# A change to a kernel

A Trainium2 kernel in raw Bass. Each change is traced through the code before it is run; then its result is given, and at the end why.

## The inputs

From the reference program:

~~~python
kernel_name = 'mk_recurrent_d2_jaxref_r8_93f330'
~~~

The reference program's inputs, by name, type and shape:

~~~text
L0_attn_x: float32 [32, 256, 128]
L0_attn_ln1_g: float32 [2, 128]
L0_attn_ln1_b: float32 [2, 128]
L0_attn_ln2_g: float32 [2, 128]
L0_attn_ln2_b: float32 [2, 128]
L0_attn_wq: float32 [2, 128, 128]
L0_attn_bq: float32 [2, 128]
L0_attn_wk: float32 [2, 128, 128]
L0_attn_bk: float32 [2, 128]
L0_attn_wv: float32 [2, 128, 128]
L0_attn_bv: float32 [2, 128]
L0_attn_wo: float32 [2, 128, 128]
L0_attn_w1: float32 [2, 128, 512]
L0_attn_b1: float32 [2, 512]
L0_attn_w2: float32 [2, 512, 128]
L0_ffn_router_w: float32 [64, 128]
L0_ffn_w_gate: float32 [64, 128, 96]
L0_ffn_w_up: float32 [64, 128, 96]
L0_ffn_w_down: float32 [64, 96, 128]
L0_ffn_ws_gate_up: float32 [128, 192]
L0_ffn_ws_down: float32 [96, 128]
L1_attn_Wq: float32 [128, 128]
L1_attn_bq: float32 [128]
L1_attn_Wk: float32 [2, 128, 128]
L1_attn_bk: float32 [2, 128]
L1_attn_Wv: float32 [2, 128, 128]
L1_attn_bv: float32 [2, 128]
L1_attn_Wo: float32 [128, 128]
L1_attn_bo: float32 [128]
L1_attn_ln_g: float32 [128]
L1_attn_ln_b: float32 [128]
L1_ffn_gate_w: float32 [128, 32]
L1_ffn_shared_gate_w: float32 [128, 256]
L1_ffn_shared_up_w: float32 [128, 256]
L1_ffn_shared_down_w: float32 [256, 128]
L1_ffn_routed_gate_w: float32 [32, 128, 256]
L1_ffn_routed_up_w: float32 [32, 128, 256]
L1_ffn_routed_down_w: float32 [32, 256, 128]
~~~

## The kernel

This version passes the check below. Parts that the changes do not touch are left out, as marked.

~~~python
from contextlib import ExitStack
import concourse.bass as bass
from concourse import mybir
F32 = mybir.dt.float32
BF16 = mybir.dt.bfloat16
I32 = mybir.dt.int32
U32 = mybir.dt.uint32
ALU = mybir.AluOpType
ACT = mybir.ActivationFunctionType
X_AXIS = mybir.AxisListType.X
P = 128
C = 128
# ... lines 13 to 16 left out
TPU = S // P
HALF = B // 2
HT = NT // 2
DEPTH = 2
HEADS = 2
DH = C // HEADS
FC = 4
E0, CAP, F0 = 64, 64, 96
# ... lines 25 to 28 left out
EPT = E0 // HALF
# ... lines 30 to 42 left out
def mixed_layers(nc, x, w0, cols, rows, rot, cst, ws, wsd, we0, wd0, w1, we1, out):
# ... lines 44 to 50 left out
    with ctx:
# ... lines 52 to 99 left out
        def fronts(n):
            if n < 0:
                return [0]
            if n < HALF - 1:
                return [p for p in (2 * n + 1, 2 * n + 2) if p < HALF]
            return [n + 1] if n + 1 < FR else []
        def fronts_through(n):
            return sum(len(fronts(m)) for m in range(-1, n + 1))
# ... lines 108 to 111 left out
        R_STEPS = HALF // 2 + 1
        def by_tile(ap):
            return ap.rearrange("p (t c) -> p t c", t=TPU)
        pb = [ps[:, n, :] for n in range(8)]
# ... lines 116 to 140 left out
        z1 = [z[:, :, :, :].rearrange("p g t c -> p (g t) c"), early([P, 2 * TPU, C])]
# ... lines 142 to 154 left out
        root, less = (early([P, HALF, 2 * TPU]) for _ in range(2))
# ... lines 156 to 158 left out
        hs = early([P, 2 * TPU, F0])
        hsT = early([F0, 2 * TPU * P])
# ... lines 161 to 177 left out
        EP = EPT // 2
# ... lines 179 to 186 left out
        N_W = P // 16
        N_Z = SORTED_TILES // HALF
        PICK = 9
        KEYS = PICK + 5
        def layers():
            s = sems("layer", ["stats1", "xn", "z1", "zT1", "xl1", "rstd1", "qk", "qk_sb", "v", "v_sb", "scores", "mx", "probs",
# ... lines 193 to 205 left out
            with nc.Block() as block:
                @block.sync
                def _(sp):
# ... lines 209 to 212 left out
                    def rows_out(n):
                        for p in fronts(n):
# ... lines 215 to 219 left out
                            if p + FRONT_ROOM < HALF:
                                sp.wait_ge(s["z1"], p + 1)
                                load_x(p + FRONT_ROOM)
                    def weights_out(n):
                        sp.wait_ge(s["wrow"], n + 1)
                        for k, p in enumerate(routed(n)):
# ... lines 226 to 253 left out
                    for n in range(HALF):
                        if 0 < n <= R_STEPS:
# ... lines 256 to 261 left out
                        if n == PICK:
# ... lines 263 to 275 left out
                def _(pool):
                    def front(n, k, p):
                        pool.wait_ge(s["stats1"], p + 1)
                        pool.tensor_tensor(ve1[:, k, 0, :], mv1[:, k, :, 1], EPS4[:, :], ALU.add)
                        pool.tensor_scalar(ve1[:, k, 1, :], mv1[:, k, :, 1], 1.0 + EPS, EPS * EPS, ALU.mult, ALU.add)
                        pool.tensor_scalar(nm1[:, k, :], mv1[:, k, :, 0], -1.0, None, ALU.mult)
                        pool.drain()
# ... lines 283 to 288 stand in the diff
                        last.then_inc(s["z1"], 1)
                        for t in range(2 * TPU):
                            last = pool.tensor_scalar(x_tile(p, t // TPU, t % TPU), xin[:, p % FRONT_ROOM, t, :],
# ... lines 292 to 295 left out
                        pool.tensor_tensor(root[:, p, :], rt1[:, k, :], rs1[:, k, 0, :], ALU.mult)
                        pool.drain()
                        pool.tensor_scalar(less[:, p, :], root[:, p, :], -1.0, None, ALU.mult).then_inc(s["root"], 1)
# ... lines 299 to 331 left out
                    def gathers(i):
# ... lines 333 to 340 left out
                        for j in range(EP):
                            at = EP * i + j
                            pool.indirect_dma_start(out=xe[i % 2][:, j, :], out_offset=None, in_=xw[:, :],
                                                    in_offset=bass.IndirectOffsetOnAxis(ap=gidx[:, at:at + 1], axis=0),
                                                    bounds_check=TOK - 1).then_inc(rows_in[j], 16)
                    def scatter(i, n):
                        half = slice(n % 2 * CAP, (n % 2 + 1) * CAP)
                        at = EPT * i + n
# ... lines 349 to 355 left out
                        pool.indirect_dma_start(out=ffn0[:, :],
                                                out_offset=bass.IndirectOffsetOnAxis(ap=sidx[:, at:at + 1], axis=0),
# ... lines 358 to 382 left out
                    for n in range(HALF):
                        if 0 < n <= R_STEPS:
                            token_weights(n - 1)
                        for k, f in enumerate(fronts(n)):
                            if f < HALF:
                                front(n, k, f)
                            else:
                                front_late(f)
                        if n == PICK:
# ... lines 392 to 399 left out
                    for f in fronts(HALF):
# ... lines 401 to 405 left out
                def _(pe):
                    def turn1(f, k):
                        pe.wait_ge(s["z1"], f + 1)
                        for t in range(2 * TPU):
                            last = pe.transpose(pb[6 + k][:, t * P:(t + 1) * P], z1[k][:, t, :], ident)
                        last.then_inc(s["zT1"], 1)
                    def logits(f, k):
                        pe.wait_ge(s["xl1"], f + 1)
                        for t in range(2 * TPU):
                            last = pe.matmul(pb[6][:, (2 * TPU * k + t) * E0:(2 * TPU * k + t + 1) * E0],
                                             ring[:, f % RING, t * P:(t + 1) * P], WS[:, 0:E0], start=True, stop=True)
                        last.then_inc(s["logits"], 1)
                    def token_words(n):
                        pe.wait_ge(s["key"], n + 1)
                        pairs = len(routed(n))
                        for k in range(pairs):
                            for g in range(2):
                                for t in range(TPU):
                                    at = ((g * pairs + k) * TPU + t) * N_W
                                    last = pe.matmul(pb[7][0:E0, at:at + N_W], kk[:, k, TPU * g + t, :], SUM[:, :],
# ... lines 426 to 437 left out
                    def expert_hidden(i):
                        pe.wait_ge(s["xeT"], i + 1)
                        pe.wait_ge(wg_in, 16 * (i + 1))
                        for j in range(EP):
                            for h in range(2):
                                half = slice(h * CAP, (h + 1) * CAP)
                                last = pe.matmul(pb[6][half, j * 2 * F0:(j + 1) * 2 * F0], xeT[:, j, half],
                                                 wg[:, 2 * j + h, :], start=True, stop=True)
                        last.then_inc(s["eg"], 1)
                    def expert_turn(i):
                        pe.wait_ge(s["eh"], i + 1)
                        for j in range(EP):
                            last = pe.transpose(pb[7][0:F0, j * P:(j + 1) * P], he[:, j, :], ident)
# ... lines 451 to 460 left out
                    def shared_hidden(n, g):
                        for t in range(TPU):
                            last = pe.matmul(pb[6 + g][:, t * 2 * F0:(t + 1) * 2 * F0],
                                             ring[:, n % RING, (TPU * g + t) * P:(TPU * g + t + 1) * P],
# ... lines 465 to 471 stand in the diff
                    def shared_down(n):
                        pe.wait_ge(s["hsT"], n + 1)
                        for t in range(2 * TPU):
                            last = pe.matmul(pb[4][:, t * C:(t + 1) * C], hsT[:, t * P:(t + 1) * P], WSD[:, :],
# ... lines 476 to 479 left out
                    def queries(n, g):
                        for j in range(2):
                            last = pe.matmul(pb[4 + g][:, j * S:(j + 1) * S], attention_weights(n)[j],
                                             ring[:, n % RING, g * S:(g + 1) * S], start=True, stop=True)
                        last.then_inc(s["qk"], 1)
# ... lines 485 to 489 left out
                    def turn2(p, g):
                        pe.wait_ge(s["z2"], 2 * p + g + 1)
                        for t in range(TPU):
                            last = pe.transpose(pb[6][:, g * S + t * P:g * S + (t + 1) * P], z2[:, g, t, :], ident)
                        last.then_inc(s["zT2"], 1)
                    def hidden(p, g, halves=(0, 1)):
                        for half in halves:
                            if half == 0:
                                pe.wait_ge(s["xl2"], 2 * p + g + 1)
                            for f in (2 * half, 2 * half + 1):
                                last = pe.matmul(pb[2 * g + half][:, f % 2 * S:(f % 2 + 1) * S],
                                                 W0[:, p // HALF, 512 + f * P:512 + (f + 1) * P], zT2[:, g, :],
                                                 start=True, stop=True)
                            last.then_inc(s["hid"], 1)
                    def hidden_out(p, g, halves=(0, 1)):
# ... lines 505 to 513 left out
                    def scores(n, g):
# ... lines 515 to 517 left out
                        for t in range(TPU):
                            for h in range(HEADS):
# ... lines 520 to 522 left out
                        last.then_inc(s["scores"], 1)
                    def prob_turn(n, g, heads=(0, 1)):
                        for h in heads:
                            pe.wait_ge(s["probs"], HEADS * (2 * n + g) + h + 1)
                            for t in range(TPU):
                                for k in range(TPU):
                                    last = pe.transpose(pb[2 * g + h][:, k * S + t * P:k * S + (t + 1) * P],
                                                        pr[:, g, h, t, k * P:(k + 1) * P], ident)
                            last.then_inc(s["pT"], 1)
                    def attention(n, g):
                        pe.wait_ge(s["v_sb"], n + 1)
                        pe.wait_ge(s["pT_sb"], HEADS * (2 * n + g) + HEADS)
                        for k in range(TPU):
                            for h in range(HEADS):
                                d = slice(h * DH, (h + 1) * DH)
                                last = pe.matmul(pb[2 * g][d, 0:S], v[:, g, k, d], pT[:, g, h, k, :],
                                                 start=(k == 0), stop=(k == TPU - 1))
                        last.then_inc(s["pv"], 1)
                    def project(n, g):
                        pe.wait_ge(s["attT"], 2 * n + g + 1)
                        for t in range(TPU):
                            for h in range(HEADS):
                                d = slice(h * DH, (h + 1) * DH)
                                last = pe.matmul(pb[2 * g + h][:, (1 - h) * S + t * C:(1 - h) * S + (t + 1) * C],
                                                 attT[d, g, t * P:(t + 1) * P], attention_weights(n)[3][d, :],
# ... lines 548 to 558 stand in the diff
                            pe.wait_ge(s["folded"], 3)
# ... lines 560 to 605 stand in the diff
                            pe.wait_ge(s["firsts"], 1)
                            for h in range(2):
                                last = pe.matmul(pb[6][h * CAP:(h + 1) * CAP, 0:E0], lst[:, :], ident[0:E0, 0:E0],
                                                 start=True, stop=True)
                            last.then_inc(s["turned"], 1)
                    def step_late(n):
                        att, p, i = n < FR, n - 1, n - HALF
                        if att:
                            pe.wait_ge(s["xl1"], n + 1)
                            pe.wait_ge(s["xout"], 2 * n - 3)
                            if i == 0:
                                pe.wait_ge(s["ff"], n)
                            queries(n, 0)
                            pe.wait_ge(s["xout"], 2 * n - 2)
                            queries(n, 1)
                        turn2(p, 0)
# ... lines 622 to 625 left out
                        hidden(p, 0, [0])
                        turn2(p, 1)
                        hidden(p, 0, [1])
                        hidden(p, 1, [0])
                        if att:
                            expert_rows(i)
                        hidden(p, 1, [1])
                        if att:
                            scores(n, 0)
                            expert_hidden(i)
                            scores(n, 1)
                        hidden_out(p, 0, [0])
                        if att:
                            prob_turn(n, 0, [0])
                        hidden_out(p, 1, [0])
                        if att:
                            prob_turn(n, 0, [1])
                            prob_turn(n, 1, [0])
                        hidden_out(p, 0, [1])
                        if att:
                            prob_turn(n, 1, [1])
                            attention(n, 0)
                            attention(n, 1)
                            project(n, 0)
                        hidden_out(p, 1, [1])
                        if att:
                            pe.wait_ge(s["eh"], i + 1)
                            for k, f in enumerate(fronts(n)):
                                turn1(f, k)
                            expert_turn(i)
                            project(n, 1)
                            expert_down(i)
                    pe.wait_ge(ld_first, 32)
                    turn1(0, 0)
                    pe.wait_ge(ld_fold, 48)
                    pe.wait_ge(s["consts"], 1)
                    pe.matmul(pb[1][:, 0:E0 + 2 * F0], mean_of[:, :], WS[:, :], start=True, stop=True)
                    shifts(0, 0)
                    pe.wait_ge(s["folded"], 1)
                    logits(0, 0)
# ... lines 666 to 671 left out
                def _(act):
                    def front(f, k):
                        act.wait_ge(s["zT1"], f + 1)
                        act.activation(ring[:, f % RING, :], pb[6 + k], ACT.Identity, bias=one[:, 0:1]).then_inc(s["xl1"], 1)
                    def logits(n):
                        pairs = [f for f in fronts(n) if f < HALF]
                        if not pairs:
                            return
                        act.wait_ge(s["logits"], pairs[-1] + 1)
                        if n >= 0:
                            act.wait_ge(s["key"], n + 1)
                        act.activation(lg[:, 0:len(pairs), :, :].rearrange("p k t e -> p (k t e)"),
                                       pb[6][:, 0:len(pairs) * 2 * TPU * E0], ACT.Copy).then_inc(s["lg"], len(pairs))
# ... lines 685 to 691 left out
                    def token_exps(n, k):
# ... lines 693 to 695 left out
                                act.wait_ge(s["wrow"], n)
                        if k < len(routed(n)):
                            for t in range(2 * TPU):
# ... lines 699 to 712 stand in the diff
                    def shared_rows(n):
                        act.wait_ge(s["down"], n + 1)
                        if n:
# ... lines 716 to 721 left out
                    def expert_gates(i):
                        act.wait_ge(s["eg"], i + 1)
                        act.activation(he[:, :, :], pb[6][:, 0:EP * 2 * F0]
                                       .rearrange("p (j f) -> p j f", j=EP)[:, :, 0:F0], ACT.Silu)\
                           .then_inc(s["es"], 1)
                    def expert_turned(i):
                        act.wait_ge(s["ehTp"], i + 1)
                        act.activation(heT[:, :, :].rearrange("p j c -> p (j c)"), pb[7][0:F0, 0:EP * P], ACT.Copy)\
                           .then_inc(s["ehT"], 1)
                    def expert_out(i):
# ... lines 732 to 734 left out
                        for n in range(EPT):
                            half = slice(n % 2 * CAP, (n % 2 + 1) * CAP)
                            at = EPT * i + C + n
                            last = act.activation(ye[half, n // 2, :], pb[7][half, n // 2 * C:(n // 2 + 1) * C],
                                                  ACT.Identity, scale=xe[i % 2][half, n // 2, at:at + 1])
# ... lines 740 to 744 left out
                    def hidden(p, g, half):
                        act.wait_ge(s["hid"], 2 * (2 * p + g) + half + 1)
                        for f in (2 * half, 2 * half + 1):
                            act.activation(hT[:, g, f, :], pb[2 * g + half][:, f % 2 * S:(f % 2 + 1) * S],
                                           ACT.Silu, bias=BHS[:, p // HALF, f:f + 1], scale=GELU).then_inc(s["hT"], 1)
                    def affine2(p, g):
                        act.wait_ge(s["zT2"], 2 * p + g + 1)
                        act.activation(zT2[:, g, :], pb[6][:, g * S:(g + 1) * S], ACT.Identity, bias=col(p // HALF, B2),
                                       scale=col(p // HALF, G2)).then_inc(s["xl2"], 1)
                    def probs(n, g):
                        act.wait_ge(s["mx"], 2 * n + g + 1)
                        for h in range(HEADS):
                            for t in range(TPU):
                                last = act.activation(pr[:, g, h, t, :], pb[2 * g + h][:, t * S:(t + 1) * S], ACT.Exp,
                                                      bias=nmx[:, g, h * TPU + t:h * TPU + t + 1],
# ... lines 760 to 785 stand in the diff
                            token_words(n)
                    def step_late(n):
                        att, p, i = n < FR, n - 1, n - HALF
                        affine2(p, 0)
                        affine2(p, 1)
                        hidden(p, 0, 0)
                        hidden(p, 0, 1)
                        hidden(p, 1, 0)
                        if att:
                            expert_rows(i)
                        hidden(p, 1, 1)
                        if att:
                            probs(n, 0)
                            probs(n, 1)
# ... lines 800 to 802 left out
                            for k, f in enumerate(fronts(n)):
                                front(f, k)
# ... lines 805 to 810 left out
                    front(0, 0)
                    logits(-1)
# ... lines 813 to 817 left out
                def _(dve):
                    def stats(n, src):
                        for k, f in enumerate(fronts(n)):
# ... lines 821 to 825 left out
                        for k, f in enumerate(fronts(n)):
# ... lines 827 to 829 left out
                    def rows_of(f, t):
                        return xin[:, f % FRONT_ROOM, t, :] if f < HALF else x_tile(f - HALF, t // TPU, t % TPU)
                    def z1_late(f):
                        dve.wait_ge(s["rstd1"], f - HALF + 1)
                        for t in range(2 * TPU):
                            last = dve.tensor_scalar(z1[0][:, t, :], rows_of(f, t), mv1[:, 0, t, 0:1],
                                                     rs1[:, 0, 0, t:t + 1], ALU.subtract, ALU.mult)
                        last.then_inc(s["z1"], 1)
# ... lines 838 to 846 left out
                    def best(n):
# ... lines 848 to 850 left out
                        dve.wait_ge(s["root"], routed_through(n))
# ... lines 852 to 857 left out
                    def chosen(n, m):
# ... lines 859 to 867 left out
                    def weighed(n):
# ... lines 869 to 871 left out
                                                 ALU.is_lt, ALU.mult)
                        dve.drain()
                        dve.tensor_reduce(sw[:, 0:k, :].rearrange("p k t -> p (k t)"),
# ... lines 875 to 887 stand in the diff
                        dve.scalar_tensor_tensor(work, words, 0.0, CST[0:E0, C_WORD:C_WORD + TOK // 16], ALU.is_gt, ALU.mult)
                        dve.drain()
                        dve.scalar_tensor_tensor(work, work, float(2 ** 24), words, ALU.subtract, ALU.add)
# ... lines 891 to 924 left out
                    def joined(above, scale):
# ... lines 926 to 934 left out
                        if scale > 1:
                            dve.scalar_tensor_tensor(dst, dst, float(scale), part[:, :, :], ALU.mult, ALU.add)
                            dve.drain()
                    def search(n, k):
                        at = 4 * (n - PICK) + k
                        if at == 0:
                            word_values()
                        elif 1 <= at <= 8:
                            first_words(at - 1, at)
                        elif at == 9:
                            cut(4, True)
                        elif at == 10:
                            joined(3.0, 16)
                        elif 11 <= at <= 14:
                            first_parts(2 * (at - 11), 2 * (at - 11) + 2)
                        elif at == 15:
                            cut(1, False)
                        elif at == 16:
                            joined(4.0, 1)
                        elif 17 <= at <= 20:
                            first_parts(2 * (at - 17), 2 * (at - 17) + 2)
                        elif at == 21:
                            dve.tensor_copy(em[:, :], CST[0:CAP, C_ONE:C_ONE + E0]).then_inc(s["firsts"], 1)
                    def listed():
                        dve.wait_ge(s["turned"], 1)
# ... lines 960 to 971 left out
                    def expert_products(i):
                        dve.wait_ge(s["es"], i + 1)
                        dve.tensor_tensor(he[:, :, :], pb[6][:, 0:EP * 2 * F0]
                                          .rearrange("p (j f) -> p j f", j=EP)[:, :, F0:2 * F0], he[:, :, :],
# ... lines 976 to 982 left out
                    def heads_of(n, g):
                        dve.wait_ge(s["qk"], 2 * n + g + 1)
                        for j in range(2):
                            last = dve.tensor_tensor(qk[:, g, j, :], pb[4 + g][:, j * S:(j + 1) * S],
                                                     ROT[:, j * S:(j + 1) * S], ALU.mult)
                        last.then_inc(s["qk_sb"], 1)
                    def largest(n, g):
                        dve.wait_ge(s["scores"], 2 * n + g + 1)
                        for h in range(HEADS):
                            last = dve.tensor_reduce(nmx[:, g, h * TPU:(h + 1) * TPU],
# ... lines 993 to 1000 stand in the diff
                    def sums(n, g):
                        dve.wait_ge(s["probs"], HEADS * (2 * n + g) + HEADS)
                        dve.reciprocal(rsm[:, g, :, :], sm[:, g, :, :])
                    def attended(n, g):
                        dve.wait_ge(s["pv"], 2 * n + g + 1)
                        dve.tensor_copy(attT[:, g, :], pb[2 * g][:, 0:S]).then_inc(s["attT"], 1)
                    def residual(n, g):
# ... lines 1008 to 1011 left out
                        for h in range(HEADS):
# ... lines 1013 to 1024 left out
                    def result(p, g):
                        if g == 0 and p < HALF:
                            dve.wait_ge(xn_out[p % 2], xn_sent(p))
# ... lines 1028 to 1082 stand in the diff
                            dve.tensor_scalar(W0[:, 1, 1024:1536], W0[:, 1, 1024:1536], 1.0 / GELU, None, ALU.mult)
                    def rows_ahead(n):
                        for f in fronts(n):
                            stats(n, rows_of)
                    def z1_ahead(n):
                        for f in fronts(n):
                            dve.wait_ge(s["zT1"], f)
                            z1_late(f)
                    def step_late(n):
                        att, p, i = n < FR, n - 1, n - HALF
                        if att:
                            heads_of(n, 0)
                            heads_of(n, 1)
                            largest(n, 0)
                            largest(n, 1)
                            turned(n, 0)
                            turned(n, 1)
                            attended(n, 0)
                            sums(n, 0)
                        result(p, 0)
                        if att:
                            expert_products(i)
                            attended(n, 1)
                            sums(n, 1)
                            residual(n, 0)
                        result(p, 1)
# ... lines 1109 to 1116 left out
                    stats(-1, rows_of)
# ... lines 1118 to 1121 left out
                    dve.tensor_tensor(WS[:, :], WS[:, :], pb[1][:, 0:E0 + 2 * F0], ALU.add).then_inc(s["folded"], 1)
                    fold(0, 0)
                    for l in range(DEPTH):
                        dve.tensor_scalar(BHS[:, l, :], COL[:, l * NCOL + BH:l * NCOL + BH + FC], GELU, None, ALU.mult)
                    dve.tensor_scalar(W0[:, 0, 1024:1536], W0[:, 0, 1024:1536], 1.0 / GELU, None, ALU.mult)
                    dve.wait_ge(ld_w, 48)
# ... lines 1128 to 1133 stand in the diff
                    z1_ahead(HALF)
                    for n in range(HALF, FR + 1):
                        step_late(n)
        layers()
        TE = sb("TE", [1, SORTED_TILES // IN_FLIGHT + 1, 2 * IN_FLIGHT], I32)
        PT = 2 * TPU
        W_WO, W_GATE, W_SG, W_SU, W_SD = 640, 768, 800, 1056, 1312
        we1_in, table_ready = sem("mx_we1"), sem("mx_table_ready")
        def stage3(block):
            s = sems("mx", ["proj", "qkb", "vb", "v1", "sq", "n2", "nrm", "kn", "gu", "sgate", "hmul", "down",
                            "sh", "states", "state", "qTp", "qT", "lin", "stats", "rstd", "z2", "zTp", "zT", "wo", "s1",
                            "tef", "table", "idx", "gsil", "x1", "statsA", "rstdA", "zA", "xTp", "xT", "logits", "lg",
# ... lines 1146 to 1178 left out
            at = [E1 * 768 - 4 * PT * C]
            xi, gv = ([carve(big[:, :], at, [P, PT, C]) for _ in range(2)] for _ in range(2))
# ... lines 1181 to 1199 left out
            class Step:
                def __init__(self, i, m, r):
# ... lines 1202 to 1208 left out
                    self.ahead = {0: r, -1: r - 1 + m, -2: r - 1, 2: r + 1, 4: r + 2}
# ... lines 1210 to 1218 left out
            def _(sp):
# ... lines 1220 to 1222 left out
                def rows(k):
                    m = k.m
                    if k.placed_ahead(0):
                        for g in range(2):
                            sp.wait_ge(placed[m][g], 16 * TPU * k.ahead[0])
# ... lines 1228 to 1248 left out
            def _(pool):
# ... lines 1250 to 1260 left out
                def rstd(p, g):
                    pool.wait_ge(s["stats"], 2 * p + g + 1)
# ... lines 1263 to 1275 left out
                def key(k):
                    m = 1 - k.m
                    if k.placed_ahead(-1):
                        for g in range(2):
                            pool.wait_ge(placed[m][g], 16 * TPU * k.ahead[-1])
# ... lines 1281 to 1313 left out
            def _(pe):
                def project(i, m, g, b):
# ... lines 1316 to 1324 left out
                def hidden(p, m, g):
                    pe.wait_ge(s["qkb"], 2 * p + g + 1)
                    for n in range(2 * TPU):
                        last = pe.matmul(pb[2 * g + n // 2][:, n % 2 * S:(n % 2 + 1) * S],
                                         W1[:, W_SG + n * P:W_SG + (n + 1) * P], xT[m][:, g, :], start=True, stop=True)
                    last.then_inc(s["gu"], 1)
# ... lines 1331 to 1338 left out
                def queries(p, g, b):
                    for t in range(TPU):
                        last = pe.transpose(pb[b][:, t * P:(t + 1) * P], qkp[g][:, t, 0:C], ident)
                    last.then_inc(s["qTp"], 1)
# ... lines 1343 to 1347 left out
                def logits(j, m):
                    pe.wait_ge(s["xT"], 2 * j + 2)
                    for g in range(2):
                        for t in range(TPU):
                            last = pe.matmul(logit_bank[:, TPU * g + t, :], xT[m][:, g, t * P:(t + 1) * P],
                                             W1[:, W_GATE:W_GATE + E1], start=True, stop=True)
                    last.then_inc(s["logits"], 1)
# ... lines 1355 to 1362 left out
                def attention(p, g):
                    pe.wait_ge(s["qT"], 2 * p + g + 1)
                    pe.wait_ge(s["state"], 2 * p + g + 1)
                    for t in range(TPU):
                        last = pe.matmul(pb[4 + g][:, S + t * C:S + (t + 1) * C], qT[:, g, t * P:(t + 1) * P],
                                         stt_[g], start=True, stop=True)
                    last.then_inc(s["lin"], 1)
# ... lines 1370 to 1453 left out
            def _(act):
                def rooted(i, g):
                    act.wait_ge(s["vb"], 2 * i + g + 1)
                    act.activation(qkp[g][:, :, :], ps[:, 2 * g:2 * g + 2, 0:3 * C], ACT.Silu).then_inc(s["qkb"], 1)
# ... lines 1458 to 1464 left out
                def gate(p, g):
                    act.wait_ge(s["gu"], 2 * p + g + 1)
                    act.activation(hid[g], pb[2 * g], ACT.Silu).then_inc(s["sgate"], 1)
                def queries(k, g, b):
                    if k.turn:
                        act.wait_ge(s["xTp"], 2 * (k.i + 1) + g + 1)
                    act.wait_ge(s["qTp"], 2 * (k.i - 1) + g + 1)
                    act.activation(qT[:, g, :], pb[b][:, half], ACT.Copy).then_inc(s["qT"], 1)
                def turned(j, m, g, b):
                    act.wait_ge(s["xTp"], 2 * j + g + 1)
                    act.activation(xT[m][:, g, :], pb[b][:, other], ACT.Copy).then_inc(s["xT"], 1)
                def row_room(k, lag, m, g):
                    if k.placed_ahead(lag):
                        act.wait_ge(placed[m][g], 16 * TPU * k.ahead[lag])
# ... lines 1479 to 1489 left out
                def affine(p, g, b):
                    act.wait_ge(s["zTp"], 2 * p + g + 1)
                    act.activation(zT[:, g, :], pb[b][:, half], ACT.Identity, bias=lb, scale=ls).then_inc(s["zT"], 1)
                def gate_rows(k, lag):
                    m = k.m
                    act.wait_ge(ld[m], 32 * (k.ahead[lag] + 1))
                    act.activation(gv[m], gv[m], ACT.Silu).then_inc(s["gsil"], 1)
# ... lines 1497 to 1507 left out
                def scaled(k):
# ... lines 1509 to 1511 left out
                    for t in range(PT):
                        last = act.activation(rb[m][:, t // TPU, t % TPU, 0:C], zA[m][:, t, :], ACT.Identity,
                                              scale=sc[:, t:t + 1])
# ... lines 1515 to 1559 left out
            def _(dve):
# ... lines 1561 to 1586 left out
                def stats(p, g):
                    dve.wait_ge(s["lin"], 2 * p + g + 1)
                    for t in range(TPU):
                        dve.bn_stats(st[:, g, t, :], pb[4 + g][:, S + t * C:S + (t + 1) * C])
                def moments(p, g):
                    for t in range(TPU):
                        last = dve.bn_aggr(mv[:, g, t, :], st[:, g, t, :])
                    last.then_inc(s["stats"], 1)
                def result(k, g, b):
                    m, p = k.m, k.i - 2
                    if k.placed_ahead(-2):
                        dve.wait_ge(placed[m][g], 16 * TPU * k.ahead[-2])
                    dve.wait_ge(s["wo"], 2 * p + g + 1)
                    dve.tensor_tensor(rb[m][:, g, :, R_S1:R_SH], by_tile(pb[b][:, half]), b_o, ALU.add)\
                       .then_inc(s["s1"], 1)
# ... lines 1602 to 1617 left out
                def scores(k):
                    i = k.i
                    if k.end:
                        dve.wait_ge(s["wo"], 2 * (i - 2) + 1)
                    dve.wait_ge(s["logits"], i + 1)
                    dve.tensor_copy(lr[k.m], logit_bank).then_inc(s["lg"], 1)
                def best(i, m):
                    for t in range(PT):
                        last = dve.max(out=m8[:, t, :], in_=lr[m][:, t, :])
                    last.then_inc(s["top"], 1)
# ... lines 1628 to 1665 left out
                def slots(k):
                    m = k.m
                    if k.placed_ahead(-2):
                        for g in range(2):
                            dve.wait_ge(placed[m][g], 16 * TPU * k.ahead[-2])
# ... lines 1671 to 1789 left out
        def stage4(block):
            n_t = IN_FLIGHT
            chunks = SORTED_TILES // n_t
            s = sems("s4", ["xTp", "xT", "w", "gu", "silu", "h", "yp", "sum", "silu2", "done", "go"])
            row_in, end_in, put = ([sem(f"s4_{n}{b}") for b in range(2)] for n in ("row_in", "end_in", "put"))
            room = X[:, :, :].rearrange("p t c -> p (t c)")
            at = [0]
# ... lines 1797 to 1803 left out
            def gu(k):
# ... lines 1805 to 1837 left out
            def _(pe):
                def up(t, k):
# ... lines 1840 to 1846 left out
                    last.then_inc(s["gu"], 1)
# ... lines 1848 to 1889 left out
            def _(act):
# ... lines 1891 to 1897 left out
                def result(j, b):
                    act.wait_ge(s["sum"], j + 1)
                    act.activation(un[b], un[b], ACT.Silu).then_inc(s["silu2"], 1)
                def chunk(c, b, last=False):
                    if not last:
                        e = experts(c + 1)[1]
                    for k in range(n_t):
                        act.wait_ge(s["gu"], n_t * c + k + 1)
                        act.activation(hb[k], gu(k)[:, 0:F1], ACT.Silu).then_inc(s["silu"], 1)
# ... lines 1907 to 1924 left out
            def _(dve):
                def product(t, k):
                    dve.wait_ge(s["silu"], t + 1)
                    dve.tensor_tensor(hb[k], gu(k)[:, F1:2 * F1], hb[k], ALU.mult).then_inc(s["h"], 1)
# ... lines 1929 to 2064 left out
~~~

## The check

Each version is built for the chip and then run in the instruction-level simulator with its race detector on. The run must end, and the outputs must be finite and agree with the reference within bounds. A version can fail by a data race, a semaphore race, a deadlock, NaN or inf, wrong values, a read of memory that it has not written, or a refusal by the build. The simulator fills memory that was never written with NaN and refuses most reads of bytes that still belong to an earlier tile.

## Change 1, to the kernel above

~~~diff
--- before.py
+++ after.py
@@ -283,6 +283,8 @@
                         pool.tensor_tensor(rs1[:, k, :, :].rearrange("p k t -> p (k t)"),
                                            ve1[:, k, :, :].rearrange("p k t -> p (k t)"), MHALF4[:, :], ALU.pow)
                         pool.drain()
+                        if n >= 0 and k < len(fronts(n - 1)):
+                            pool.wait_ge(s["zT1"], fronts(n - 1)[k] + 1)
                         for t in range(2 * TPU):
                             last = pool.tensor_scalar(z1[k][:, t, :], xin[:, p % FRONT_ROOM, t, :], nm1[:, k, t:t + 1],
                                                       rs1[:, k, 1, t:t + 1], ALU.add, ALU.mult)
@@ -465,7 +467,7 @@
                                              WS[:, E0:E0 + 2 * F0], start=True, stop=True)
                         last.then_inc(s["gu"], 1)
                     def shared_turn(n):
-                        pe.wait_ge(s["hs"], n + 1)
+                        pe.wait_ge(s["hs"], 2 * n + 2)
                         for t in range(2 * TPU):
                             last = pe.transpose(pb[7][0:F0, t * P:(t + 1) * P], hs[:, t, :], ident)
                         last.then_inc(s["hsTp"], 1)
@@ -548,11 +550,14 @@
                                                  start=True, stop=True)
                         last.then_inc(s["wo"], 1)
                     def step(n):
-                        ffn = n > 0
+                        ffn, p, ahead = n > 0, n - 1, fronts(n)
                         pe.wait_ge(s["xl1"], n + 1)
                         if n:
                             pe.wait_ge(s["ff"], n)
                         queries(n, 0)
+                        if n > 1:
+                            pe.wait_ge(s["xout"], 2 * n - 2)
+                        queries(n, 1)
                         if n <= R_STEPS:
                             pe.wait_ge(s["lg"], routed_through(n))
                         if n == PICK + 1:
@@ -560,46 +565,54 @@
                         if n == KEYS + 1:
                             pe.wait_ge(s["listed"], 1)
                         if ffn:
-                            turn2(n - 1, 0)
-                        if n > 1:
-                            pe.wait_ge(s["xout"], 2 * n - 2)
-                        queries(n, 1)
-                        if ffn:
-                            hidden(n - 1, 0)
-                            turn2(n - 1, 1)
+                            turn2(p, 0)
                         if 0 < n <= R_STEPS:
                             pe.wait_ge(s["words"], n)
                         values(n)
                         if ffn:
-                            hidden(n - 1, 1)
+                            hidden(p, 0, [0])
+                            turn2(p, 1)
+                            hidden(p, 0, [1])
+                            hidden(p, 1)
+                        shared_hidden(n, 0)
                         scores(n, 0)
+                        scores(n, 1)
                         if ffn:
-                            hidden_out(n - 1, 0)
-                        scores(n, 1)
-                        shared_hidden(n, 0)
-                        prob_turn(n, 0)
+                            hidden_out(p, 0, [0])
                         pe.wait_ge(s["v_sb"], n + 1)
                         shared_hidden(n, 1)
+                        if ffn:
+                            hidden_out(p, 1, [0])
+                        prob_turn(n, 0, [0])
+                        if ffn:
+                            hidden_out(p, 0, [1])
+                        if ahead:
+                            pe.wait_ge(s["hs"], 2 * n + 1)
+                            turn1(ahead[0], 0)
+                        prob_turn(n, 0, [1])
+                        prob_turn(n, 1, [0])
+                        if ffn:
+                            hidden_out(p, 1, [1])
+                        prob_turn(n, 1, [1])
                         attention(n, 0)
-                        prob_turn(n, 1)
+                        attention(n, 1)
                         project(n, 0)
-                        if ffn:
-                            hidden_out(n - 1, 1)
+                        project(n, 1)
                         shared_turn(n)
-                        attention(n, 1)
-                        for k, f in enumerate(fronts(n)):
-                            if k:
-                                pe.wait_ge(s["hsT"], n + 1)
-                            turn1(f, k)
+                        if ahead and ahead[0] < HALF:
+                            logits(ahead[0], 0)
+                        pe.wait_ge(s["hsT"], n + 1)
+                        if len(ahead) > 1:
+                            turn1(ahead[1], 1)
                         if ffn:
                             pe.wait_ge(s["xout"], 2 * n - 1)
                         shared_down(n)
-                        project(n, 1)
-                        for k, f in enumerate(fronts(n)):
-                            if f < HALF:
-                                logits(f, k)
                         if n < R_STEPS:
+                            if len(ahead) > 1:
+                                pe.wait_ge(s["xl1"], ahead[1] + 1)
                             token_words(n)
+                        if len(ahead) > 1:
+                            logits(ahead[1], 1)
                         if n == PICK:
                             shifts(1, 6)
                         if n == KEYS:
@@ -699,14 +712,14 @@
                                 last = act.activation(ex[:, k, t, :], lg[:, k, t, :], ACT.Exp, bias=nl[:, k, t:t + 1],
                                                       scale=root[:, routed(n)[k], t:t + 1])
                             last.then_inc(s["lexp"], 1)
-                    def shared_gates(n):
-                        for t in range(2 * TPU):
-                            if t % TPU == 0:
-                                act.wait_ge(s["gu"], 2 * n + t // TPU + 1)
-                            last = act.activation(hs[:, t, :], pb[6 + t // TPU][:, t % TPU * 2 * F0:t % TPU * 2 * F0 + F0],
-                                                  ACT.Silu, scale=root[:, n, t:t + 1])
-                            if t % TPU == TPU - 1:
-                                last.then_inc(s["sg"], 1)
+                    def shared_gates(n, g):
+                        if n == 0:
+                            act.wait_ge(s["root"], 1)
+                        act.wait_ge(s["gu"], 2 * n + g + 1)
+                        for t in range(TPU):
+                            last = act.activation(hs[:, TPU * g + t, :], pb[6 + g][:, t * 2 * F0:t * 2 * F0 + F0],
+                                                  ACT.Silu, scale=root[:, n, TPU * g + t:TPU * g + t + 1])
+                        last.then_inc(s["sg"], 1)
                     def shared_turned(n):
                         act.wait_ge(s["hsTp"], n + 1)
                         act.activation(hsT[:, :], pb[7][0:F0, :], ACT.Copy).then_inc(s["hsT"], 1)
@@ -760,26 +773,28 @@
                                                       accum_out=sm[:, g, t, h:h + 1])
                             last.then_inc(s["probs"], 1)
                     def step(n):
-                        ffn = n > 0
-                        if ffn:
-                            affine2(n - 1, 0)
-                            hidden(n - 1, 0, 0)
-                            affine2(n - 1, 1)
-                            hidden(n - 1, 0, 1)
+                        p, ahead = n - 1, fronts(n)
+                        if n:
+                            affine2(p, 0)
+                            affine2(p, 1)
+                            hidden(p, 0, 0)
                         values(n)
-                        if ffn:
-                            hidden(n - 1, 1, 0)
-                            hidden(n - 1, 1, 1)
+                        if n:
+                            hidden(p, 0, 1)
+                            hidden(p, 1, 0)
+                            hidden(p, 1, 1)
+                        shared_gates(n, 0)
                         probs(n, 0)
+                        probs(n, 1)
                         if n < R_STEPS:
                             token_exps(n, 0)
-                        probs(n, 1)
-                        if n < R_STEPS:
                             token_exps(n, 1)
-                        shared_gates(n)
+                        shared_gates(n, 1)
+                        if ahead:
+                            front(ahead[0], 0)
                         shared_turned(n)
-                        for k, f in enumerate(fronts(n)):
-                            front(f, k)
+                        if len(ahead) > 1:
+                            front(ahead[1], 1)
                         shared_rows(n)
                         logits(n)
                         if n < R_STEPS:
@@ -875,13 +890,12 @@
                                           ex[:, 0:k, :, :].rearrange("p k t e -> p (k t) e"), X_AXIS, ALU.add)
                         dve.drain()
                         dve.reciprocal(rsw[:, 0:k, :], sw[:, 0:k, :]).then_inc(s["wsum"], 1)
-                    def shared_products(n):
-                        for t in range(2 * TPU):
-                            if t % TPU == 0:
-                                dve.wait_ge(s["sg"], 2 * n + t // TPU + 1)
-                            last = dve.scalar_tensor_tensor(hs[:, t, :],
-                                                            pb[6 + t // TPU][:, t % TPU * 2 * F0 + F0:t % TPU * 2 * F0 + 2 * F0],
-                                                            root[:, n, t:t + 1], hs[:, t, :], ALU.mult, ALU.mult)
+                    def shared_products(n, g):
+                        dve.wait_ge(s["sg"], 2 * n + g + 1)
+                        for t in range(TPU):
+                            at = TPU * g + t
+                            last = dve.scalar_tensor_tensor(hs[:, at, :], pb[6 + g][:, t * 2 * F0 + F0:(t + 1) * 2 * F0],
+                                                            root[:, n, at:at + 1], hs[:, at, :], ALU.mult, ALU.mult)
                         last.then_inc(s["hs"], 1)
                     def word_values():
                         dve.wait_ge(s["words"], R_STEPS)
@@ -993,8 +1007,8 @@
                                                      pb[2 * g + h].rearrange("p (t k) -> p t k", t=TPU),
                                                      X_AXIS, ALU.max, negate=True)
                         last.then_inc(s["mx"], 1)
-                    def turned(n, g):
-                        for h in range(HEADS):
+                    def turned(n, g, heads=(0, 1)):
+                        for h in heads:
                             dve.wait_ge(s["pT"], HEADS * (2 * n + g) + h + 1)
                             dve.tensor_copy(pT[:, g, h, :, :].rearrange("p k q -> p (k q)"), pb[2 * g + h])\
                                .then_inc(s["pT_sb"], 1)
@@ -1028,55 +1042,56 @@
                         dve.wait_ge(s["y"], 2 * p + g + 1)
                         dve.tensor_tensor(X[:, tiles(p % HALF, g), :], by_tile(pb[4 + g][:, 0:S]), R[:, g, :, :],
                                           ALU.add).then_inc(s["xout"], 1)
+                    def between(n, k):
+                        if n < R_STEPS:
+                            if k == 0:
+                                best(n)
+                            elif k < 3:
+                                chosen(n, k - 1)
+                            else:
+                                weighed(n)
+                        if PICK <= n <= KEYS:
+                            search(n, k)
                     def step(n):
-                        ffn = n > 0
+                        ffn, p = n > 0, n - 1
                         if n == KEYS + 1:
                             listed()
                         if n == PICK + 1:
                             fold(1, 6)
                         heads_of(n, 0)
-                        if n < R_STEPS:
-                            best(n)
+                        heads_of(n, 1)
                         if n == KEYS + 1:
                             places()
-                        if PICK <= n <= KEYS:
-                            search(n, 0)
-                        heads_of(n, 1)
-                        if fronts(n):
-                            dve.wait_ge(s["z1"], fronts_through(n - 1))
-                            stats(n, rows_of)
-                        if PICK <= n <= KEYS:
-                            search(n, 1)
+                        between(n, 0)
                         largest(n, 0)
+                        between(n, 1)
+                        largest(n, 1)
+                        shared_products(n, 0)
+                        turned(n, 0, [0])
+                        between(n, 2)
+                        turned(n, 0, [1])
+                        turned(n, 1, [0])
                         if ffn:
-                            result(n - 1, 0)
-                        largest(n, 1)
-                        turned(n, 0)
-                        sums(n, 0)
-                        if n < R_STEPS:
-                            chosen(n, 0)
-                        if PICK <= n <= KEYS:
-                            search(n, 2)
+                            result(p, 0)
+                        turned(n, 1, [1])
                         attended(n, 0)
-                        if n < R_STEPS:
-                            chosen(n, 1)
-                        turned(n, 1)
-                        sums(n, 1)
-                        shared_products(n)
+                        if ffn:
+                            result(p, 1)
+                        attended(n, 1)
+                        shared_products(n, 1)
                         for f in fronts(n):
                             if f >= HALF:
                                 z1_late(f)
+                        sums(n, 0)
                         residual(n, 0)
-                        attended(n, 1)
                         moments(0)
-                        if ffn:
-                            result(n - 1, 1)
+                        sums(n, 1)
                         residual(n, 1)
                         moments(1)
-                        if n < R_STEPS:
-                            weighed(n)
-                        if PICK <= n <= KEYS:
-                            search(n, 3)
+                        if n < HALF - 1 and fronts(n + 1):
+                            dve.wait_ge(s["z1"], fronts_through(n))
+                            stats(n + 1, rows_of)
+                        between(n, 3)
                         if n == PICK - 1:
                             dve.wait_ge(ld_late, 48)
                             shifted(1)
@@ -1128,6 +1143,8 @@
                     dve.tensor_copy(SUM[:, :], CST[:, C_SUM:C_SUM + P // 16])
                     dve.tensor_copy(TRI[:, :], CST[:, C_TRI:C_TRI + P])
                     dve.tensor_copy(ONES[:, :], CST[:, C_ONE:C_ONE + P])
+                    dve.wait_ge(s["z1"], 1)
+                    stats(0, rows_of)
                     for n in range(HALF):
                         step(n)
                     rows_ahead(HALF)
~~~

### Trace

1. Hunks in order.
 - Pool `front`: new wait on `zT1` before the writes of `z1[k]`.
 - PE `shared_turn`: `hs` threshold n+1 becomes 2n+2.
 - PE `step`: reordered. `queries(n, 1)` is earlier, `hidden`/`hidden_out`/`prob_turn` are split by halves and heads, `turn1(ahead[0], 0)` moves up behind `hs >= 2n+1`, `logits` is split, and there is an `xl1` wait before `token_words`. Banks 0 to 7.
 - ACT `shared_gates`: per g, with a `root` wait for n == 0.
 - ACT `step`: reordered; `front(ahead[0], 0)` precedes `shared_turned`.
 - DVE `shared_products`: per g, `hs` now +2 per step.
 - DVE `turned`: takes heads.
 - DVE `step`: reordered; `between` is added; `stats` is done one step ahead; `z1_late` sits after `shared_products(n, 1)`.
 - DVE start: waits `z1 >= 1`, then runs `stats(0, rows_of)`.

2. Constants. The lines that set S, B and FR are left out. `turn2` puts g = 1 at column S of a bank of 512 fp32, so S = 256 fits and TPU = 2. `EPT = E0 // HALF` is used in pairs, and `n == KEYS + 1` = 15 occurs in `step`. HALF = 16 fits, with R_STEPS = 9. `fronts(-1)` = [0], `fronts(0)` = [1, 2], `fronts(6)` = [13, 14], `fronts(7)` = [15], `fronts(8..14)` = []. `fronts(15)` = [16] if 16 < FR. The DVE runs `for n in range(HALF, FR + 1): step_late(n)` with `att` = n < FR, and `rows_ahead(HALF)` precedes it, so FR exceeds HALF. The argument below only needs the last `step`, n = HALF-1, for which `fronts` gives [HALF].

3. Does the pool's new wait hang? For n = 0, k = 0 it waits for `zT1 >= 1`, given by `turn1(0, 0)` before the steps. For n = 1, k = 0 and 1 it waits for 2 and 3, given by PE step 0. At n = 7 it waits for 14, given in step 6. Each is one PE step back, and `turn1` itself waits only for z1, here of earlier fronts. It closes. It stands for the order that the later `stats` used to give through `heads_of(n, 1)`.

4. Does `stats(n + 1)` overwrite `mv1` too early? It waits for `z1 >= fronts_through(n)`, and the old call `stats(n)` waited for `fronts_through(n - 1)`. That is the same pair of rounds, one step earlier. The printed reads of `mv1` in `front`, those for `ve1` and `nm1`, come before a drain and before the z1 increment. For n = 0 the threshold is 3. The pool's fronts 1 and 2 need `stats1 >= 2` and 3, given by `stats(0, rows_of)` before the loop. This closes on the printed reads; lines 292 to 295 are left out.

5. `hs` arithmetic. `shared_products(n, g)` increments once per g, so the count is 2n+1 and then 2n+2. PE waits for 2n+1 before `turn1(ahead[0], 0)` overwrites bank 6, and for 2n+2 in `shared_turn`. With n = 0: 1, then 2. With n = 15: 31, then 32. Consistent.

6. Is `root[:, n]` ready for the earlier `shared_gates(n, 0)`? For n = 0 there is `act.wait_ge(s["root"], 1)`. For n = 1, ACT has been through `front(2, 1)`, hence `zT1 >= 3`, hence `z1 >= 3`. The pool gives that z1 only after the drains of front 2, which follow the root write of front 1. The same chain covers n = 2 through 4. Later steps have z1 counts well past n. Ordered.

7. Bank 6 and bank 7 reuse in PE `step`. `shared_hidden(n, 0)` writes bank 6 after `hidden(p, 1)` has waited for `xl2 >= 2p+2`, so `affine2` has read it. `logits(ahead[0], 0)` waits for `xl1`, so the front has read bank 6. `turn1(ahead[1], 1)` writes bank 7 after `hsT >= n+1`. `token_words` writes bank 7 after `xl1 >= ahead[1]+1`. The split `hidden_out` keeps the half order 0, 1 per bank, as `step_late` already calls it; its flags are in left-out lines.

8. Ordinary steps: does the early `turn1(ahead[0], 0)` wait for anything behind itself? For n = 0 it is front 1, needing `z1 >= 2` from the pool, which needs `stats1 >= 2`, done before DVE step 0. For n = 7 it is front 15, needing `z1 >= 16`, with statistics from DVE step 6. In n = 8 to 14 `ahead` is empty. So z1 for f < HALF comes from the pool and nothing loops.

9. The last step, n = 15, is different: who produces z1 for f = 16? The pool loop calls `front_late(f)` when f is not below HALF. DVE `z1_late` first does `dve.wait_ge(s["rstd1"], f - HALF + 1)`, then writes `z1[0]` and does `last.then_inc(s["z1"], 1)`. Fronts 0 to 15 give z1 = 16, so the 17th increment is that of DVE `z1_late(16)`. `turn1(16, 0)` begins with `pe.wait_ge(s["z1"], f + 1)`, that is 17.

10. Where is each placed in step 15? PE: `prob_turn(n, 0, [0])`, `hidden_out(p, 0, [1])`, `pe.wait_ge(s["hs"], 2 * n + 1)`, `turn1(ahead[0], 0)`, and only then `prob_turn(n, 0, [1])`. DVE: `shared_products(n, 0)`, `turned(n, 0, [0])`, `between(n, 2)`, `turned(n, 0, [1])`, ..., `attended(n, 1)`, `shared_products(n, 1)`, and only then `z1_late(f)`.

11. Semaphore values. `pT` increments once per head: 60 after steps 0 to 14, and 61 after `prob_turn(15, 0, [0])`. DVE `turned(15, 0, [1])` waits for 2·30+1+1 = 62. That 62nd increment belongs to `prob_turn(15, 0, [1])`, behind `turn1(16, 0)` in the PE's stream, which sits at `z1 >= 17`. The 17th z1 belongs to DVE code behind `turned(15, 0, [1])`. Each engine has its own instruction stream and meets the others only through semaphores, as the Trainium skill's architecture page states, so neither stream passes its wait.

12. Could another writer supply z1 = 17? `z1_ahead(HALF)` also increments z1, but it comes after the `step` loop on the same DVE. The other printed increment is in the pool's `front`, called only for f < HALF. In the earlier order `turn1` came after `attention(n, 1)`, and DVE `z1_late` stood before `attended(n, 1)` and needed only `turned`, `attended(n, 0)` and `shared_products`, all reachable. The move of `turn1` ahead of the remaining transposes, with `z1_late` left behind `turned` and `attended`, creates the cycle.

13. Weighing. The bank reuse and scalar reads examined above close on printed waits, save for the left-out lines named. The cycle in step 15 depends on no timing: PE waits for z1 = 17, DVE waits for pT = 62, and each increment lies behind the other's wait. It is certain once the last `step` is reached, and no failure before that point follows from the printed lines. The forecast is that the run does not end: a deadlock between PE and DVE at n = HALF-1.

Verdict before the run: it deadlocks (chance of passing: 3 in 100).

### Result

The version deadlocked.

~~~text
DeadlockException: Deadlock detected!
simulate(): machine quiescent with 46 timeline(s) still parked — deadlock:
  core 0 I-272: parked on SemWait { wait: SyncWait { sync_type: semaphore, id: 142, ant_name: Some("layer_ff"), wait_mode: sem_ge_imm, wait_value: Some(16), wait_reg: None }, receive_overhead_ns: 0 }
  core 0 I-3652: parked on SemWait { wait: SyncWait { sync_type: semaphore, id: 102, ant_name: Some("layer_z1"), wait_mode: sem_ge_imm, wait_value: Some(17), wait_reg: None }, receive_overhead_ns: 29 }
~~~

## Trying a fix

Steps 9 to 11 found this: `layer_z1` with `wait_value: Some(17)` is `turn1(16, 0)` in step 15, ahead of the transpose that `turned(15, 0, [1])` needs. The `layer_ff` wait for 16 likely starves downstream; 44 parked timelines are not shown. Only this late front must follow `attention(n, 1)`.

~~~diff
--- before.py
+++ after.py
@@ -587,5 +587,5 @@
                         if ffn:
                             hidden_out(p, 0, [1])
-                        if ahead:
+                        if ahead and ahead[0] < HALF:
                             pe.wait_ge(s["hs"], 2 * n + 1)
                             turn1(ahead[0], 0)
@@ -597,4 +597,7 @@
                         attention(n, 0)
                         attention(n, 1)
+                        if ahead and ahead[0] >= HALF:
+                            pe.wait_ge(s["hs"], 2 * n + 1)
+                            turn1(ahead[0], 0)
                         project(n, 0)
                         project(n, 1)
~~~

Before the deferred `turn1(16, 0)`, PE has issued every transpose and both attentions, so DVE can reach `z1_late(16)`. ACT receives `zT1` 17 before `shared_turned`, and PE reaches `shared_turn` without waiting for ACT's front. Fronts below HALF keep their early place. Bank 6 keeps its `hs` wait. The remaining risk is a race in the reordered banks, or a fault in the late steps, that the deadlock hid. Chance of passing: 81 in 100.

The patched version passed the check.

The run confirms that the cycle is gone and that no fault behind it fails the check; the patched version was not run on a chip. The patch cures the fault, giving up the early `turn1` for front 16. "must follow `attention(n, 1)`" holds only while `z1_late` stays behind `attended(n, 1)`; moving it before `turned(n, 0, [0])` would also break the cycle. "every transpose" is too wide: `shared_turn(n)` comes later. The `layer_ff` remark guesses at left-out lines.

## Why change 1 failed

The earlier kernel was protected by its order: `turn1` came after all `prob_turn` and `attention` calls, so nothing that the DVE needed before `z1_late` lay behind it.

The rule that a wait must not stand ahead of work its own producer needs comes from the code, with the Trainium skill's statement that engines have their own instruction streams and meet only through semaphores. A chip would hang too (not run).

The trace in hindsight. The forecast was right. Steps 9 to 11 decided it. One side remark in step 12 is false: the earlier `z1_late` "needed only `turned`, `attended(n, 0)` and `shared_products`". On the in-order DVE it also stood behind `heads_of`, `largest` and `result(n - 1, 0)`; their PE producers preceded the old `turn1` too, so the conclusion holds.

Step 6's close, "Later steps have z1 counts well past n", also fails at n = 15: the pool's `front` gives only 16, and its 16th increment precedes front 15's write of `root[:, p, :]`. That order must come from elsewhere, perhaps the DVE's `root` wait in `best`, which the printed lines do not settle.

Steps 4 and 7 rested partly on left-out lines, which they said. The patched version keeps the pool wait and the early `stats`, and the bank order of steps 3 to 7 except that front 16 is turned later, so its run raises no objection to them in the simulator.

To carry over. When a wait is moved earlier in one engine's stream, find the producer of its last count, including a late-iteration producer on another engine, and check that nothing ahead of that producer needs work now behind the wait.
